# A change to a kernel

A Trainium2 kernel in raw Bass. Each change is traced through the code before it is run; then its result is given, and at the end why.

## The inputs

The reference program's inputs, by name, type and shape:

~~~text
L0_attn_x: float32 [4, 512, 256]
L0_attn_Wx: float32 [512, 256]
L0_attn_Wz: float32 [512, 256]
L0_attn_WB: float32 [8192, 256]
L0_attn_WC: float32 [8192, 256]
L0_attn_Wdt: float32 [64, 256]
L0_attn_Wlam: float32 [64, 256]
L0_attn_Wth: float32 [4096, 256]
L0_attn_A_log: float32 [64]
L0_attn_Bn_w: float32 [128]
L0_attn_Cn_w: float32 [128]
L0_attn_B_bias: float32 [64, 128]
L0_attn_C_bias: float32 [64, 128]
L0_attn_Wout: float32 [256, 512]
L0_ffn_Wr: float32 [64, 256]
L0_ffn_Wg: float32 [64, 256, 96]
L0_ffn_Wu: float32 [64, 256, 96]
L0_ffn_Wd: float32 [64, 96, 256]
~~~

## The kernel

This version passes the check below. Parts that the changes do not touch are left out, as marked.

~~~python
# ... lines 1 to 4 stand in the diff
F32 = mybir.dt.float32
F32R = mybir.dt.float32r
I32, U32 = mybir.dt.int32, mybir.dt.uint32
ALU = mybir.AluOpType
ACT = mybir.ActivationFunctionType
AX_X = mybir.AxisListType.X
P = 128
BATCH, SEQ, D = 4, 512, 256
SG = 2
KD = D // P
# ... lines 15 to 17 left out
NH2 = BATCH // SG
NBK = 2 * NE
# ... lines 20 to 22 left out
NH, HP, NS = 64, 8, 128
NP = NH // 2
CL = 64
NC = SEQ // CL
DIN = NH * HP
KI = DIN // P
UN = 4
PW = 2 * HP
ROWW = 2 * SEQ + 32 * NC
BCW, THW = 4 * KD * P, KD * P
ATW = BCW + THW
# ... lines 34 to 36 left out
class Signal:
    def __init__(self, every, ctx, nc, name, ahead=0, unit=1):
        self.sem, self.first, self.unit = ctx.enter_context(nc.semaphore(name)), 1 + ahead, unit
        every.append(self)
    def at(self, n):
        return n * self.unit + self.first
# ... lines 43 to 50 left out
def build(nc, x_in, w_gu, w_down, w_router, w_att, w_x, w_z, w_dtl, w_dth, a_log, w_out, bias_in, norm_w_in,
          rank_in, ident_in, cst_in, out):
    with ExitStack() as ctx:
        signals = []
        def ev(name, ahead=0):
            return Signal(signals, ctx, nc, name, ahead)
        def arr(name):
            return Signal(signals, ctx, nc, name, unit=16)
        def soft(name):
            return Signal(signals, ctx, nc, name, ahead=-1, unit=16)
        def sb_in(c):
            return lambda name, shape, dt=F32: c.enter_context(nc.sbuf_tensor(name, shape, dt))
        bank = [ctx.enter_context(nc.psum_tensor(f"bank{i}", [P, SEQ], F32)) for i in range(8)]
        sb = sb_in(ctx)
        xs = sb("xs", [P, BATCH, KD, SEQ])
# ... lines 66 to 82 left out
        before, every = sb("before", [P, P], F32R), sb("every", [P, P], F32R)
        col = sb("col", [P, 2])
        with ExitStack() as ffn_ctx:
            sb = sb_in(ffn_ctx)
# ... lines 87 to 107 left out
            with ExitStack() as route_ctx:
                sb = sb_in(route_ctx)
                xn1, xc1, sq1 = (sb(n, [P, KD, SEQ]) for n in ("xn1", "xc1", "sq1"))
# ... lines 111 to 119 stand in the diff
        sb = sb_in(attn_ctx)
        xbc = [sb(f"xbc{i}", [P, 4, SEQ]) for i in range(4)]
# ... lines 122 to 136 left out
        dt_bc, al_bc = ([sb(f"{n}{i}", [P, SEQ]) for i in range(2)] for n in ("dt_bc", "al_bc"))
# ... lines 138 to 143 stand in the diff
        wdtl_sb = xbc[2][:, 0, 0:KD * 2 * NH].rearrange("p (k n) -> p k n", k=KD)
# ... lines 145 to 169 left out
        row_dram = nc.dram_tensor("row_dram", [NP, 2, ROWW], F32, kind="Internal").ap()
        rr_dram = [nc.dram_tensor(f"rr_dram{i}", [8, SEQ], F32, kind="Internal").ap() for i in range(2)]
        a_const, a_x = arr("a_const"), arr("a_x")
        a_wgu, a_out = arr("a_wgu"), arr("a_out")
        a_zf, a_sc = [arr(f"a_zf{i}") for i in range(NH2)], [soft(f"a_sc{i}") for i in range(NH2)]
        a_xg, a_wd, a_ys = ([arr(f"{n}{i}") for i in range(c)] for n, c in (("a_xg", NXG), ("a_wd", NWD), ("a_ys", NYS)))
        a_yk = [soft(f"a_yk{i}") for i in range(TOPK)]
        e_init, e_phase = ev("e_init"), ev("e_phase")
        e_mean, e_xc, e_sq, e_var, e_std, e_rstd, e_xn, e_xh, e_xl = (
            ev(n) for n in "e_mean e_xc e_sq e_var e_std e_rstd e_xn e_xh e_xl".split())
        e_lg, e_sub, e_ex, e_chain, e_mask, e_rank, e_tc, e_row = (
            ev(n) for n in "e_lg e_sub e_ex e_chain e_mask e_rank e_tc e_row".split())
        e_idx, e_owner, e_w8, e_xtT, e_xt = (ev(n) for n in "e_idx e_owner e_w8 e_xtT e_xt".split())
# ... lines 183 to 190 stand in the diff
            e.wait_ge(e_phase.sem, e_phase.at(5 * (n + 1)))
            e.nop(nofuse=True)
        def stream(s):
            if isinstance(s, int):
                return lambda k: xs[:, s, k, :]
            return lambda k: xs[:, bass.ds(s, 1), k, :].rearrange("p a t -> p (a t)")
        e_rb = ev("e_rb")
        LN_TILES = [(xc, sq, xn, xh, xl, std, rstd, bank[2], bank[3]),
                    (xc1, sq1, xn1, None, None, std1, rstd1, bank[4], bank[5])]
        def layernorm_pe(e, r, streams):
            runs = [(r + i, x) + LN_TILES[i] for i, x in enumerate(streams)]
            for r, x, xc, sq, xn, h, l, std, rstd, mb, vb in runs:
                for k in range(KD):
                    ins = e.matmul(mb[:, :], mean_w[:, :], x(k), start=k == 0, stop=k == KD - 1)
                ins.then_inc(e_mean.sem, 1)
            for r, x, xc, sq, xn, h, l, std, rstd, mb, vb in runs:
                e.wait_ge(e_sq.sem, e_sq.at(r + 1))
                for t in range(TT):
                    for k in range(KD):
                        ins = e.matmul(vb[:, t:t + 1], sq[:, k, t * P:(t + 1) * P], mean_w[:, 0:1], start=k == 0, stop=k == KD - 1)
                ins.then_inc(e_var.sem, 1)
            for r, x, xc, sq, xn, h, l, std, rstd, mb, vb in runs:
                e.wait_ge(e_rstd.sem, e_rstd.at(r + 1))
                for t in range(TT):
                    ins = e.matmul(mb[:, t * P:(t + 1) * P], rstd[:, t:t + 1].to_broadcast([P, P]), ident[:, :], start=True, stop=True)
                ins.then_inc(e_rb.sem, 1)
        def layernorm_dve(e, r, streams, b=None):
            runs = [(r + i, x) + LN_TILES[i] for i, x in enumerate(streams)]
            for r, x, xc, sq, xn, h, l, std, rstd, mb, vb in runs:
                e.wait_ge(e_mean.sem, e_mean.at(r + 1))
                for k in range(KD):
                    ins = e.tensor_tensor(xc[:, k, :], x(k), mb[:, :], ALU.subtract)
                ins.then_inc(e_xc.sem, 1)
            for r, x, xc, sq, xn, h, l, std, rstd, mb, vb in runs:
                e.wait_ge(e_std.sem, e_std.at(r + 1))
                e.reciprocal(rstd[:, :], std[:, :]).then_inc(e_rstd.sem, 1)
            for r, x, xc, sq, xn, h, l, std, rstd, mb, vb in runs:
                e.wait_ge(e_rb.sem, e_rb.at(r + 1))
                for k in range(KD):
                    e.tensor_tensor(xn[:, k, 0:SEQ], xc[:, k, :], mb[:, :], ALU.mult).then_inc(e_xn.sem, 1)
            for r, x, xc, sq, xn, h, l, std, rstd, mb, vb in runs if b is not None else ():
                for k in range(KD):
                    e.wait_ge(e_xh.sem, e_xh.at(KD * b + k + 1))
                    e.tensor_tensor(l[:, k, :], xn[:, k, 0:SEQ], h[:, k, :].bitcast(F32), ALU.subtract).then_inc(e_xl.sem, 1)
        def layernorm_act(e, r, streams, b=None):
            runs = [(r + i, x) + LN_TILES[i] for i, x in enumerate(streams)]
            for r, x, xc, sq, xn, h, l, std, rstd, mb, vb in runs:
                e.wait_ge(e_xc.sem, e_xc.at(r + 1))
                e.activation(sq[:, :, :], xc[:, :, :], ACT.Square).then_inc(e_sq.sem, 1)
            for r, x, xc, sq, xn, h, l, std, rstd, mb, vb in runs:
                e.wait_ge(e_var.sem, e_var.at(r + 1))
                e.activation(std[:, :], vb[:, 0:TT], ACT.Sqrt, bias=eps_ln[:, 0:1]).then_inc(e_std.sem, 1)
            for r, x, xc, sq, xn, h, l, std, rstd, mb, vb in runs if b is not None else ():
                for k in range(KD):
                    e.wait_ge(e_xn.sem, e_xn.at(KD * r + k + 1))
                    e.activation(h[:, k, :], xn[:, k, 0:SEQ], ACT.Copy).then_inc(e_xh.sem, 1)
# ... lines 247 to 251 left out
        half_streams = lambda h: [stream(h * SG + s) for s in range(SG)]
        per_half = lambda a, h, n: a[:, h * n:h * n + n] if isinstance(h, int) else a[:, bass.ds(h * n, n)]
        def route_pe(e, g, h, r):
            e.wait_ge(e_xt.sem, e_xt.at(4 * g))
            e.wait_ge(e_owner.sem, e_owner.at(g))
            layernorm_pe(e, r, half_streams(h))
            for s in range(SG):
                x = (xn, xn1)[s]
                e.wait_ge(e_xn.sem, e_xn.at(KD * (r + s + 1)))
# ... lines 261 to 290 left out
        def route_dve(e, g, h, r):
# ... lines 292 to 304 left out
            e.tensor_tensor(lg[:, :, :], logits, wide(lmax), ALU.subtract).then_inc(e_sub.sem, 1)
# ... lines 306 to 349 left out
            e.nop(nofuse=True).then_inc(e_w8.sem, 1)
# ... lines 351 to 353 left out
        def scatter_pool(e, g, t):
# ... lines 355 to 359 left out
            for k in range(TOPK):
# ... lines 361 to 363 left out
                e.indirect_dma_start(xd[h], bass.IndirectOffsetOnAxis(idx[:, c:c + 1], 0), xt[:, h * RT + t, :], None).then_inc(a_sc[h].sem, 16)
        def gather_pool(e, g, t):
# ... lines 366 to 370 left out
            for k in range(TOPK):
                c = (h * RT + t) * TOPK + k
                e.wait_ge(e_cm.sem, e_cm.at((g * RT + t - 1) * TOPK + k + 1 if g + t else 0))
                e.indirect_dma_start(yk[:, k, :], None, yd[h], bass.IndirectOffsetOnAxis(idx[:, c:c + 1], 0)).then_inc(a_yk[k].sem, 16)
# ... lines 375 to 396 left out
        LB = NH2 * NBK
# ... lines 398 to 448 left out
        def blocks_act(e, c):
# ... lines 450 to 456 left out
            for n in range(LB):
                if n + 1 < LB:
# ... lines 459 to 463 left out
        def blocks_dve(e, c):
            B = c * LB
# ... lines 466 to 481 left out
            for n in range(LB + 2):
                if n < LB:
                    hidden(n)
                if 0 <= n - 1 < LB:
# ... lines 486 to 489 left out
                if n >= NBK + LATE and n % 2 == 1 and n < LB:
# ... lines 491 to 498 left out
        def blocks_sp(e, c):
            B = c * LB
# ... lines 501 to 510 left out
            def load_down(n, v):
                if B + n >= NWD:
                    e.wait_ge(e_dn.sem, e_dn.at(B + n - NWD + 1))
                e.dma_start(wd[n % NWD][:, :], w_down[bass.ds(v, 1), :, :].rearrange("a i d -> (a i) d")).then_inc(a_wd[n % NWD].sem, 16)
# ... lines 515 to 527 left out
            for n in range(LB + 4):
                if n + 2 < LB:
                    if n % 4 == 2:
                        v = owners(n + 2)
                    load_down(n + 2, v[(n + 2) % 4])
                if n % 4 == 2 and n >= 6:
# ... lines 534 to 561 stand in the diff
            blocks_pe(e, c)
            for t in range(RT):
                token_pe(e, NH2 * c + 1, t)
        def ffn_act(e, c, r):
            with e.Fori(0, NH2) as h:
                route_act(e, h + NH2 * c, h, h * SG + r)
            blocks_act(e, c)
        def ffn_dve(e, c, r):
            with e.Fori(0, NH2) as h:
# ... lines 571 to 576 left out
        def ffn_pool(e, c):
            for t in range(RT):
# ... lines 579 to 590 stand in the diff
            for i in range(4):
                n = slice(i * NE // 4, (i + 1) * NE // 4)
                e.dma_start(wgu[:, n], w_gu[:, n]).then_inc(a_wgu.sem, 16)
# ... lines 594 to 603 stand in the diff
                dst = xd[h].rearrange("(p b) d -> p (b d)", p=P)[:, i * n * D:(i + 1) * n * D]
                src = xg[2][:, 0:w, :].rearrange("p a d -> p (a d)").unsqueeze(1).to_broadcast([P, n // w, w * D])
                e.dma_start(dst.rearrange("p (b d) -> p b d", d=w * D), src).then_inc(a_zf[h].sem, 16)
        a_r1, a_r2, a_roww = arr("a_r1"), arr("a_r2"), arr("a_roww")
        a_rr = [arr(f"a_rr{i}") for i in range(2)]
# ... lines 609 to 614 stand in the diff
        e_t, e_R, e_D, e_xw, e_xp = ev("e_t", 6), ev("e_R"), ev("e_D"), ev("e_xw"), ev("e_xp")
        e_G, e_M, e_bte, e_bt = ev("e_G"), ev("e_M", 1), ev("e_bte"), ev("e_bt", 4)
        e_S, e_sm, e_H, e_Y, e_yev = ev("e_S", 1), ev("e_sm"), ev("e_H", 2), ev("e_Y", 3), ev("e_yev")
        e_pj, e_X, e_sqs, e_ssm, e_sr = ev("e_pj", 4), ev("e_X", 2), ev("e_sqs", 2), ev("e_ssm", 2), ev("e_sr")
        e_rl, e_p1, e_p2, e_p3, e_p4, e_p5, e_pc = (ev(n) for n in "e_rl e_p1 e_p2 e_p3 e_p4 e_p5 e_pc".split())
        e_z, e_sz, e_yT, e_gt, e_o = (ev(n) for n in "e_z e_sz e_yT e_gt e_o".split())
        W = [bank[4], bank[5], bank[6], bank[7]]
# ... lines 622 to 627 left out
        def prep_pe(e, b, r):
            def inner(t):
                for k in range(KD):
                    ins = e.matmul(xbanks[t][:, :], xn[:, k, t * P:(t + 1) * P], wx_sb[:, k, :], start=k == 0, stop=k == KD - 1)
                ins.then_inc(e_p2.sem, 1)
            e.wait_ge(a_aw.sem, a_aw.at(6 * (b + 1)))
            for k in range(KD):
                ins = e.matmul(W[0][0:NH, :], wdth_sb[:, k, :], xn[:, k, 0:SEQ], start=k == 0, stop=k == KD - 1)
            for s in range(2):
                for t in range(TT):
                    for k in range(KD):
                        ins = e.matmul(W[1 + s][:, t * P:(t + 1) * P], xn[:, k, t * P + s:(t + 1) * P + s], wdtl_sb[:, k, :],
# ... lines 640 to 650 stand in the diff
            ss_pe(e, b * NP + 1, 1)
            e.wait_ge(e_p4.sem, e_p4.at(b + 1))
            e.nop(nofuse=True)
            for k in range(NC):
# ... lines 655 to 661 stand in the diff
            for s in range(2):
                ins = e.activation(lamk[:, s], tail_of(s), ACT.Sigmoid)
            ins.then_inc(e_p3.sem, 1)
            for o, i in parts:
# ... lines 666 to 685 left out
            src = W[2][CL:P, :].rearrange("p (k a q) -> p k q a", k=NC, a=2)
            e.activation(decay_t[CL:P, :, :, :], src, ACT.Copy).then_inc(e_p3.sem, 1)
        PREP_STEPS = 12
        e_pd, e_pu, e_p6 = ev("e_pd"), ev("e_pu"), ev("e_p6")
# ... lines 690 to 694 left out
        def prep_dve(e, b):
# ... lines 696 to 707 left out
            for part in (hm, tm):
                ins = e.scalar_tensor_tensor(part(sp_e), part(sp_u), 1.0, part(sp_e), ALU.subtract, ALU.subtract)
# ... lines 710 to 712 left out
            for part in (hm, tm):
                ins = e.tensor_tensor(part(sp_l), part(sp_l), part(sp_e), ALU.subtract)
# ... lines 715 to 723 left out
            step(e.tensor_tensor(alpha, alpha, alpha0, ALU.subtract))
# ... lines 725 to 742 left out
            for t in range(TT):
                e.wait_ge(e_p2.sem, e_p2.at(TT * b + t + 1))
                src = xbanks[t][:, :].rearrange("p (n d) -> p n d", n=NH)
                ins = e.tensor_tensor(x1[:, :, t, :], src, wide(coef, t), ALU.mult)
            ins.then_inc(e_x12.sem, 1)
            e.wait_ge(e_x12.sem, e_x12.at(b + 1))
# ... lines 749 to 766 stand in the diff
            for a in range(2):
                r = slice(a * NP, (a + 1) * NP)
                e.dma_start(row_dram[:, a, 0:SEQ], hrow[r, 0:SEQ]).then_inc(a_roww.sem, 16)
                e.dma_start(row_dram[:, a, 2 * SEQ:ROWW], hrow[r, 2 * SEQ:ROWW]).then_inc(a_roww.sem, 16)
                for kp in range(2):
                    dst = row_dram[:, kp, SEQ + a * (SEQ // 2):SEQ + (a + 1) * (SEQ // 2)]
                    s4 = hrow[r, SEQ:2 * SEQ].rearrange("p (t k c) -> p t k c", t=TT, k=2)
                    e.dma_start(dst.rearrange("q (t c) -> q t c", t=TT), s4[:, :, kp, :]).then_inc(a_roww.sem, 16)
            e.wait_ge(a_roww.sem, a_roww.at(8 * (b + 1)))
            e.nop(nofuse=True)
            for m in range(2):
                dt_sp(e, m, m)
                al_sp(e, m, m)
                end_sp(e, m, m)
        def row_sp(e, dst, q, cols, sem):
            for a in range(2):
                src = row_dram[q] if isinstance(q, int) else row_dram[bass.ds(q, 1)].rearrange("a r w -> (a r) w")
                half = slice(CL * a, CL * a + CL)
                e.dma_start(dst[half, :], src[a:a + 1, cols].to_broadcast([CL, cols.stop - cols.start])).then_inc(sem, 16)
# ... lines 786 to 788 left out
            row_sp(e, al_bc[j % 2], q, slice(SEQ, 2 * SEQ), a_al[j % 2].sem)
# ... lines 790 to 796 stand in the diff
        def T_dve1(e, m, j, cnt):
            e.wait_ge(e_th.sem, e_th.at(m + 1))
            e.wait_ge(a_dt[j % 2].sem, a_dt[j % 2].at(2 * cnt))
# ... lines 800 to 803 left out
        def T_dve2(e, m, j):
# ... lines 805 to 807 left out
            e.scalar_tensor_tensor(nfr[:, :], W[2][:, :], MAGIC, cum[:, :], ALU.subtract, ALU.subtract).then_inc(e_nfr.sem, 1)
# ... lines 809 to 812 left out
        def T_act3(e, m, j):
# ... lines 814 to 816 left out
            e.activation(cs_sn[j % 2][:, 1, :], nfr[:, :], ACT.Sin, scale=-TWO_PI)
# ... lines 818 to 824 stand in the diff
                    e.wait_ge(e_X.sem, e_X.at(4 * m + i - 1))
                else:
                    e.wait_ge(e_sqs.sem, e_sqs.at(2 * m + i // 2))
                split_matmul(e, XBANK[i % 2][:, :], [(pair_w(wb[j % 2], i, k), xpair[k]) for k in range(KD)],
                             True, True).then_inc(e_pj.sem, 1)
        def ss_pe(e, m, j):
            if j % 2 == 0:
                e.wait_ge(e_sr.sem, e_sr.at(m // 2 if isinstance(m, int) else m >> 1))
# ... lines 833 to 837 left out
        def A_act(e, m, j, parts=range(4)):
            if parts[0] == 0:
                e.wait_ge(e_t.sem, e_t.at(2 * (m - 3)))
            for i in parts:
                e.wait_ge(e_pj.sem, e_pj.at(4 * m + i + 1))
# ... lines 843 to 861 left out
        e_rc = ev("e_rc")
        def R_sp(e, gm, par, cnt):
            e.wait_ge(e_sr.sem, e_sr.at(gm + 1))
            e.nop(nofuse=True)
            e.wait_ge(e_rc.sem, e_rc.at(gm))
            e.nop(nofuse=True)
            e.dma_start(rc_in[:, :], stdr.rearrange("r (c w) -> r c w", w=32)).then_inc(a_r1.sem, 16)
            e.wait_ge(e_rc.sem, e_rc.at(gm + 1))
            e.nop(nofuse=True)
            e.dma_start(rr_dram[par].rearrange("r (c w) -> (r c) w", w=32), rc[:, :]).then_inc(a_r2.sem, 16)
            e.wait_ge(a_r2.sem, a_r2.at(gm + 1))
            e.nop(nofuse=True)
            e.wait_ge(e_xcc.sem, e_xcc.at(2 * (gm - 1)))
            e.nop(nofuse=True)
            for a in range(2):
                src = rr_dram[par].rearrange("(g a) t -> a g t", a=2)[a:a + 1]
                e.dma_start(rr_bc[par][CL * a:CL * a + CL, :, :], src.to_broadcast([CL, 4, SEQ])).then_inc(a_rr[par].sem, 16)
        def F_dve1(e, n, j, cnt):
            e.wait_ge(e_X.sem, e_X.at(4 * (n + 1)))
            par = (j // 2) % 2
            if j % 2 == 0:
                e.wait_ge(a_rr[par].sem, a_rr[par].at(2 * cnt))
# ... lines 884 to 887 left out
        def F_dve2(e, n, j, cnt):
            p2, dk = j % 2, dks[j % 2]
            e.wait_ge(a_al[j % 2].sem, a_al[j % 2].at(2 * cnt))
# ... lines 891 to 939 left out
        def K1_pe(e, p, j, with_F, with_T):
# ... lines 941 to 952 left out
            for eo in range(2):
                if eo == 1:
                    e.wait_ge(e_nfr.sem, e_nfr.at(p + 1 + with_F + with_T))
                    e.nop(nofuse=True)
# ... lines 957 to 986 left out
        def K_dve2(e, p, j, cnt):
# ... lines 988 to 993 left out
            e.wait_ge(a_end[j % 4].sem, a_end[j % 4].at(2 * cnt))
# ... lines 995 to 1013 left out
        def Y_dve(e, p, q4, n, nfr_done):
            e.wait_ge(e_Y.sem, e_Y.at(p + 1))
            if isinstance(q4, int):
                dec, cols = decay_t[CL:P, :, q4:q4 + UN, :], slice(q4 * PW, (q4 + UN) * PW)
            else:
                dec, cols = decay_t[CL:P, :, bass.ds(q4, UN), :], bass.ds(q4 * PW, UN * PW)
# ... lines 1020 to 1027 left out
        e_ym = ev("e_ym")
        def in_turn(j, first, last):
            T = not (last and j == UN - 1)
            A = not last or j == 0
            SS = not last or j <= 1
            RG = j % 2 == 1 and not (last and j == 3)
            K = not (first and j == 0)
            return T, A, SS, RG, K
        def turn_pe(e, b, it, first, last):
            N, Q, NB = b * NP + it * UN, it * UN, NP // UN
# ... lines 1038 to 1047 stand in the diff
                    A_pe(e, n + 3, j + 3, ac, [0])
# ... lines 1049 to 1052 left out
                if A:
                    A_pe(e, n + 3, j + 3, ac, [1])
                if last and j >= 2:
# ... lines 1056 to 1058 left out
                if A:
                    A_pe(e, n + 3, j + 3, ac, [2])
                if K:
                    K2_pe(e, p, jp)
                if A:
                    A_pe(e, n + 3, j + 3, ac, [3])
        def turn_act(e, b, it, first, last):
            N, Q, NB = b * NP + it * UN, it * UN, NP // UN
            for j in range(UN):
                n, q, p, jp = N + j, Q + j, N + j - 1, (j - 1) % UN
                T, A, SS, RG, K = in_turn(j, first, last)
                gm = b * (NP // 2) + it * 2 + j // 2
# ... lines 1071 to 1083 left out
                if last and j >= 2:
# ... lines 1085 to 1087 left out
        def turn_pool(e, b, it, first, last):
            N, Q, NB = b * NP + it * UN, it * UN, NP // UN
            for j in range(UN):
                n, q, p, jp = N + j, Q + j, N + j - 1, (j - 1) % UN
                T, A, SS, RG, K = in_turn(j, first, last)
                gm = b * (NP // 2) + it * 2 + j // 2
# ... lines 1094 to 1099 stand in the diff
            N, Q, NB = b * NP + it * UN, it * UN, NP // UN
            for j in range(UN):
                n, q, p, jp = N + j, Q + j, N + j - 1, (j - 1) % UN
                T, A, SS, RG, K = in_turn(j, first, last)
                gm = b * (NP // 2) + it * 2 + j // 2
                if T:
                    T_dve1(e, n + 1, j + 1, b * (NP // 2) + it * 2 + (j + 1) // 2 + 1)
                if not (last and j >= 2):
                    A_dve(e, n + 2, [1])
                F_dve1(e, n, j, b * NB + it + 1)
                F_dve2(e, n, j, b * (NP // 2) + it * 2 + j // 2 + 1)
                if T:
                    T_dve2(e, n + 1, j + 1)
                if j == 1 and not first:
                    Y_dve(e, n - 2, q - 1 - UN, b * NB + it - 1, n + 1 + T)
                early = last and j >= 1
# ... lines 1116 to 1125 left out
                if K:
                    if last and j >= 2:
                        F_dve3(e, n, j, q, [1])
                    K_dve2(e, p, jp, b * NB + it + (j > 0))
                if not (last and j >= 2):
                    F_dve3(e, n, j, q, [1])
        def turn_sp(e, b, it, first, last):
            N, Q, NB = b * NP + it * UN, it * UN, NP // UN
            for j in range(UN):
# ... lines 1135 to 1140 stand in the diff
                    dt_sp(e, q + 2, j + 2)
                    e.wait_ge(e_H.sem, e_H.at(n - 1))
                    e.nop(nofuse=True)
                    end_sp(e, q + 2, j + 2)
# ... lines 1145 to 1157 stand in the diff
                    al_sp(e, q + 2, j + 2)
                if RG:
                    R_sp(e, gm + 1, (j // 2 + 1) % 2, b * NB + it + 1)
        def pairs_pe(e, b):
            N, NB, G = b * NP, NP // UN, b * (NP // 2)
# ... lines 1163 to 1169 stand in the diff
            turn_pe(e, b, NB - 1, False, True)
            p, j = N + NP - 1, UN - 1
            z_pe(e, b, 2)
            Y1_pe(e, p - 1, j - 1, 0)
            Y2_pe(e, p - 1, j - 1)
            K1_pe(e, p, j, False, False)
            K2_pe(e, p, j)
            z_pe(e, b, 3)
            Y1_pe(e, p, j, 0)
            Y2_pe(e, p, j)
        def pairs_act(e, b):
            N, NB, G = b * NP, NP // UN, b * (NP // 2)
            R_act(e, G)
            A_act(e, N + 2, 2)
            e.wait_ge(e_x12.sem, e_x12.at(b + 1))
            XP_act(e, N, 0, 0)
            T_act2(e, N, 0)
            T_act3(e, N, 0)
            turn_act(e, b, 0, True, False)
            with e.Fori(1, NB - 1) as it:
                turn_act(e, b, it, False, False)
            turn_act(e, b, NB - 1, False, True)
            p, j = N + NP - 1, UN - 1
            K_act(e, p, j)
            z_act(e, b, 2)
# ... lines 1195 to 1203 stand in the diff
            turn_pool(e, b, NB - 1, False, True)
        def pairs_dve(e, b):
            N, NB, G = b * NP, NP // UN, b * (NP // 2)
            A_dve(e, N + 2, [0])
            R_dve(e, G)
            T_dve1(e, N, 0, G + 1)
            T_dve2(e, N, 0)
            turn_dve(e, b, 0, True, False)
            with e.Fori(1, NB - 1) as it:
                turn_dve(e, b, it, False, False)
            turn_dve(e, b, NB - 1, False, True)
            p, j = N + NP - 1, UN - 1
            K_dve1(e, p, j)
            K_dve2(e, p, j, (b + 1) * NB)
            Y_dve(e, p, NP - UN, b * NB + NB - 1, N + NP)
        def pairs_sp(e, b):
            N, NB, G = b * NP, NP // UN, b * (NP // 2)
# ... lines 1221 to 1227 stand in the diff
            turn_sp(e, b, NB - 1, False, True)
            e.wait_ge(e_t.sem, e_t.at(2 * (N + NP - 3)))
# ... lines 1230 to 1235 stand in the diff
                e.wait_ge(e_sz.sem, e_sz.at(KI * b + f - 1))
# ... lines 1237 to 1243 left out
        def tail_pe(e, b):
            e.wait_ge(e_sz.sem, e_sz.at(KI * (b + 1)))
            e.wait_ge(e_yev.sem, e_yev.at((b + 1) * (NP // UN)))
            for f in range(KI):
                for t in range(TT):
                    ins = e.transpose(bank[f][:, t * P:(t + 1) * P], ysb[:, t, f * P:(f + 1) * P], ident[:, :])
                ins.then_inc(e_yT.sem, 1)
            e.wait_ge(e_gt.sem, e_gt.at(KI * (b + 1)))
            for m in range(KD):
                for f in range(KI):
                    ins = e.matmul(bank[4 + m][:, :], wo_sb[:, f, m * P:(m + 1) * P], gated[:, f, :], start=f == 0, stop=f == KI - 1)
                ins.then_inc(e_o.sem, 1)
        def tail_dve(e, b, s):
            e.wait_ge(e_Y.sem, e_Y.at((b + 1) * NP))
            for f in range(KI):
                e.wait_ge(e_sz.sem, e_sz.at(KI * b + f + 1))
                e.wait_ge(e_yT.sem, e_yT.at(KI * b + f + 1))
                e.tensor_tensor(gated[:, f, :], silu_z[f], bank[f][:, :], ALU.mult).then_inc(e_gt.sem, 1)
            for m in range(KD):
                e.wait_ge(e_o.sem, e_o.at(KD * b + m + 1))
                e.tensor_tensor(stream(s)(m), stream(s)(m), bank[4 + m][:, :], ALU.add)
        NCONST = 4
        LNF = NH2 * SG
        seq_of = lambda a, n: a[n:n + 1, :, :, :].rearrange("a p k t -> (a p) k t")
        block = ctx.enter_context(nc.Block())
        def start_signals(e, n):
            for v in signals[n::5]:
                if v.first:
                    e.sem_inc(v.sem, v.first)
        @block.tensor
        def _(e):
# ... lines 1275 to 1277 left out
            e.wait_ge(e_init.sem, e_init.at(3))
# ... lines 1279 to 1291 stand in the diff
        def _(e):
# ... lines 1293 to 1296 left out
            e.activation(col[:, :], rank_raw[:, 2 * P:], ACT.Copy).then_inc(e_init.sem, 1)
# ... lines 1298 to 1308 stand in the diff
        def _(e):
# ... lines 1310 to 1314 left out
            e.memset(half_pi[:, :], float(np.pi / 2))
# ... lines 1316 to 1324 stand in the diff
        def _(e):
            start_signals(e, 3)
            e.memset(xg[2][:, :, :], 0.0)
            e.memset(top[:, :, :], 0.0).then_inc(e_init.sem, 1)
# ... lines 1329 to 1341 stand in the diff
        def _(e):
# ... lines 1343 to 1348 left out
            for s in range(BATCH):
                e.dma_start(xs[:, s], seq_of(x_in, s)).then_inc(a_x.sem, 16)
            e.wait_ge(e_init.sem, e_init.at(3))
# ... lines 1352 to 1363 stand in the diff
                e.dma_start(seq_of(out, s), xs[:, s]).then_inc(a_out.sem, 16)
            e.wait_ge(a_out.sem, a_out.at(BATCH))
            end_phase(e, BATCH + 1)
def feature_major(w):
    return np.ascontiguousarray(w.reshape(-1, P, w.shape[1]).transpose(1, 0, 2))
def arrays_of(a):
    x = a["L0_attn_x"].transpose(0, 2, 1).reshape(BATCH, KD, P, SEQ).transpose(0, 2, 1, 3)
# ... lines 1371 to 1376 left out
    bc = np.concatenate([tiles(a["L0_attn_WB"], 2), tiles(a["L0_attn_WC"], 2)], axis=2).reshape(NP, P, BCW)
    th = tiles(a["L0_attn_Wth"], 1).reshape(NP, P, THW)
# ... lines 1379 to 1385 left out
    last = (p % CL == CL - 1).astype(np.float32)[:, None]
# ... lines 1387 to 1390 left out
    cst = np.concatenate([v.reshape(P, -1) for v in (shift, diag, last, head, chunk, one_hot)], axis=1)
    arrays = {
# ... lines 1393 to 1396 left out
        "w_att": np.concatenate([bc, th], axis=2),
# ... lines 1398 to 1410 left out
def kernel(**inputs):
    import concourse.bacc as bacc
    from concourse.bass_utils import run_bass_kernel_spmd
    arrays = arrays_of({k: np.asarray(v) for k, v in inputs.items()})
    nc = bacc.Bacc("TRN2", target_bir_lowering=False, num_devices=1)
    args = [nc.dram_tensor(n, v.shape, mybir.dt.from_np(v.dtype), kind="ExternalInput").ap() for n, v in arrays.items()]
    out = nc.dram_tensor("out_x", (BATCH, P, KD, SEQ), F32, kind="ExternalOutput").ap()
# ... lines 1418 to 1420 left out
    return np.ascontiguousarray(got.transpose(0, 3, 2, 1).reshape(BATCH, SEQ, D))
~~~

## The check

Each version is built for the chip and then run in the instruction-level simulator with its race detector on. The run must end, and the outputs must be finite and agree with the reference within bounds. A version can fail by a data race, a semaphore race, a deadlock, NaN or inf, wrong values, a read of memory that it has not written, or a refusal by the build. The simulator fills memory that was never written with NaN and refuses most reads of bytes that still belong to an earlier tile.

## Change 1, to the kernel above

~~~diff
--- before.py
+++ after.py
@@ -1,4 +1,4 @@
-from contextlib import ExitStack
+from contextlib import ExitStack, nullcontext
 import numpy as np
 import concourse.bass as bass
 from concourse import mybir
@@ -111,9 +111,6 @@
                 lg, ex, rest = (sb(n, [P, RT, NE]) for n in ("lg", "ex", "rest"))
                 comb = rest
                 chosen = sb("chosen", [P, RT, NE], F32R)
-            with ExitStack() as split_ctx:
-                sb = sb_in(split_ctx)
-                pw_raw, pw_hi = ([sb(f"{n}{i}", [P, ATW], d) for i in range(2)] for n, d in (("pw_raw", F32), ("pw_hi", F32R)))
         xd, yd = ([nc.dram_tensor(f"{n}{i}", [SLOTS, D], F32, kind="Internal").ap() for i in range(NH2)] for n in ("xd", "yd"))
         watt_dram = nc.dram_tensor("watt_dram", [NP, P, 2, ATW], F32R, kind="Internal").ap().bitcast(F32)
         attn_ctx = ctx
@@ -138,6 +135,7 @@
         end_bc = [sb(f"end_bc{i}", [P, 32 * NC]) for i in range(4)]
         rr_bc = [sb(f"rr_bc{i}", [P, 4, SEQ]) for i in range(2)]
         wb, th = ([sb(f"{n}{i}", [P, 2, w], F32R) for i in range(2)] for n, w in (("wb", BCW), ("th", THW)))
+        wb_raw, th_raw = sb("wb_raw", [P, BCW]), sb("th_raw", [P, THW])
         wx_sb = xbc[3][:, 0:KD, :]
         wz_sb = xbc[0][:, 0:KD, :]
         wo_sb = xbc[0][:, KD:, :].rearrange("p a b -> p (a b)").rearrange("p (f m) -> p f m", f=KI)
@@ -183,8 +181,6 @@
         e_xgT, e_xe, e_gu, e_sl, e_hh, e_hTm, e_hT, e_dn, e_ys = (
             ev(n) for n in "e_xgT e_xe e_gu e_sl e_hh e_hTm e_hT e_dn e_ys".split())
         e_cm, e_aT = ev("e_cm"), ev("e_aT")
-        a_praw, a_pst = [arr(f"a_praw{i}") for i in range(2)], [arr(f"a_pst{i}") for i in range(2)]
-        e_phi, e_plo = ev("e_phi"), ev("e_plo")
         e_xo = ev("e_xo")
         def end_phase(e, n):
             e.drain().then_inc(e_phase.sem, 1)
@@ -534,28 +530,6 @@
                     store_y(n // 4 - 1)
                 if n % 4 == 0 and n + 8 < LB:
                     load_x(n // 4 + 2)
-                if c == 0 and n < LB:
-                    q = n // 16 * 2
-                    if n % 16 == 2 and q > 0:
-                        presplit_store_sp(e, q - 2)
-                    if n % 16 == 6:
-                        presplit_load_sp(e, q)
-        def presplit_load_sp(e, q):
-            for i in range(2):
-                e.wait_ge(a_pst[i].sem, a_pst[i].at(q))
-                e.dma_start(pw_raw[i][:, :], w_att[q + i]).then_inc(a_praw[i].sem, 16)
-        def presplit_store_sp(e, q):
-            for i in range(2):
-                e.wait_ge(e_plo.sem, e_plo.at(q + i + 1))
-                e.dma_start(watt_dram[q + i, :, 0], pw_hi[i][:, :].bitcast(F32)).then_inc(a_pst[i].sem, 16)
-                e.dma_start(watt_dram[q + i, :, 1], pw_raw[i][:, :]).then_inc(a_pst[i].sem, 16)
-        def presplit_pool(e, q):
-            for i in range(2):
-                e.wait_ge(a_praw[i].sem, a_praw[i].at(q // 2 + 1))
-                e.wait_ge(a_pst[i].sem, a_pst[i].at(q))
-                e.tensor_copy(pw_hi[i][:, :], pw_raw[i][:, :]).then_inc(e_phi.sem, 1)
-                e.wait_ge(e_phi.sem, e_phi.at(q + i + 1))
-                e.tensor_tensor(pw_raw[i][:, :].bitcast(F32R), pw_raw[i][:, :], pw_hi[i][:, :].bitcast(F32), ALU.subtract).then_inc(e_plo.sem, 1)
         def ffn_pe(e, c, r):
             with e.Fori(0, NH2) as h:
                 route_pe(e, h + NH2 * c, h, h * SG + r)
@@ -579,12 +553,8 @@
                 scatter_pool(e, NH2 * c, t)
             for t in range(RT):
                 scatter_pool(e, NH2 * c + 1, t)
-                if c == 0:
-                    presplit_pool(e, 2 * t)
             for t in range(RT):
                 gather_pool(e, NH2 * c, t)
-                if c == 0:
-                    presplit_pool(e, NP // 2 + 2 * t)
             for t in range(RT):
                 gather_pool(e, NH2 * c + 1, t)
         def ffn_sp(e, c):
@@ -594,10 +564,6 @@
             if c == 0:
                 zero_fill_sp(e, 1, 1)
             blocks_sp(e, c)
-            if c == 0:
-                presplit_store_sp(e, NP - 2)
-                for i in range(2):
-                    e.wait_ge(a_pst[i].sem, a_pst[i].at(NP))
         def zero_fill_sp(e, h, w):
             n = SLOTS // P // 8
             for i in range(8):
@@ -609,6 +575,12 @@
         a_dt, a_al, a_end = [arr(f"a_dt{i}") for i in range(2)], [arr(f"a_al{i}") for i in range(2)], [arr(f"a_end{i}") for i in range(4)]
         a_wb, a_th = [arr(f"a_wb{i}") for i in range(2)], [arr(f"a_th{i}") for i in range(2)]
         a_aw, a_tw = arr("a_aw"), arr("a_tw")
+        a_wbr, a_thr = arr("a_wbr"), arr("a_thr")
+        a_wst, a_tst = [arr(f"a_wst{i}") for i in range(2)], [arr(f"a_tst{i}") for i in range(2)]
+        e_wbh, e_wbs, e_thh, e_ths = (ev(n) for n in "e_wbh e_wbs e_thh e_ths".split())
+        is_first = lambda b: isinstance(b, int) and b == 0
+        pair_of = lambda a, q: a[q] if isinstance(q, int) else a[bass.ds(q, 1)].rearrange(
+            "a p w -> (a p) w" if len(a.shape) == 3 else "a p h w -> (a p) h w")
         e_th, e_tu, e_cum = ev("e_th", 1), ev("e_tu"), ev("e_cum")
         e_rnd, e_nfr, e_afr, e_cs = ev("e_rnd"), ev("e_nfr"), ev("e_afr"), ev("e_cs")
         e_xb, e_xcc = ev("e_xb"), ev("e_xcc", 2)
@@ -640,11 +612,11 @@
                                        start=k == 0, stop=k == KD - 1)
             ins.then_inc(e_p1.sem, 1)
             e.wait_ge(e_xl.sem, e_xl.at(KD * (b + 1)))
-            A_pe(e, b * NP, 0, b * (NP // 2) + 1)
+            A_pe(e, b * NP, 0, None if is_first(b) else b * (NP // 2) + 1)
             inner(0)
             inner(1)
             ss_pe(e, b * NP, 0)
-            A_pe(e, b * NP + 1, 1, b * (NP // 2) + 1)
+            A_pe(e, b * NP + 1, 1, None if is_first(b) else b * (NP // 2) + 1)
             e.wait_ge(e_pd.sem, e_pd.at(b * PREP_STEPS + 3))
             inner(2)
             inner(3)
@@ -655,7 +627,7 @@
                 ins = e.matmul(W[2][CL:P, k * CL:(k + 1) * CL], dect[:, k * CL:(k + 1) * CL], ident[0:NH, 0:NH],
                                start=True, stop=True)
             ins.then_inc(e_p5.sem, 1)
-            A_pe(e, b * NP + 2, 2, b * (NP // 2) + 2)
+            A_pe(e, b * NP + 2, 2, None if is_first(b) else b * (NP // 2) + 2)
         def prep_act(e, b):
             e.wait_ge(e_p1.sem, e_p1.at(b + 1))
             parts = ((sp_e[0:NH, 0, :], W[0][0:NH, :]), (tok(sp_e, 1), steps_of(0)), (tok(sp_e, 2), steps_of(1)))
@@ -749,18 +721,75 @@
             e.memset(st_in, 0.0)
             e.memset(YB[CL:P, 0:CL], 0.0).then_inc(e_z0.sem, 1)
         e_x12, e_z0 = ev("e_x12"), ev("e_z0")
+        def wb_load_sp(e, b, q, j):
+            if is_first(b):
+                e.wait_ge(e_wbs.sem, e_wbs.at(q))
+                e.nop(nofuse=True)
+                e.dma_start(wb_raw[:, :], pair_of(w_att, q)[:, 0:BCW]).then_inc(a_wbr.sem, 16)
+            else:
+                e.dma_start(wb[j % 2][:, :, :].bitcast(F32), pair_of(watt_dram, q)[:, :, 0:BCW]).then_inc(a_wb[j % 2].sem, 16)
+        def th_load_sp(e, b, q, j):
+            if is_first(b):
+                e.wait_ge(e_ths.sem, e_ths.at(q))
+                e.nop(nofuse=True)
+                e.dma_start(th_raw[:, :], pair_of(w_att, q)[:, BCW:]).then_inc(a_thr.sem, 16)
+            else:
+                e.dma_start(th[j % 2][:, :, :].bitcast(F32), pair_of(watt_dram, q)[:, :, BCW:]).then_inc(a_th[j % 2].sem, 16)
+        def wb_store_sp(e, q, j):
+            e.wait_ge(e_wbs.sem, e_wbs.at(q + 1))
+            e.nop(nofuse=True)
+            e.dma_start(pair_of(watt_dram, q)[:, :, 0:BCW], wb[j % 2][:, :, :].bitcast(F32)).then_inc(a_wst[j % 2].sem, 16)
+        def th_store_sp(e, q, j):
+            e.wait_ge(e_ths.sem, e_ths.at(q + 1))
+            e.nop(nofuse=True)
+            e.dma_start(pair_of(watt_dram, q)[:, :, BCW:], th[j % 2][:, :, :].bitcast(F32)).then_inc(a_tst[j % 2].sem, 16)
+        def wb_split_pool(e, q, j, stored):
+            hi, lo = wb[j % 2][:, 0, :], wb[j % 2][:, 1, :]
+            e.wait_ge(a_wbr.sem, a_wbr.at(q + 1))
+            e.nop(nofuse=True)
+            if stored is not None:
+                e.wait_ge(e_pj.sem, e_pj.at(4 * (q - 1)))
+                e.nop(nofuse=True)
+                e.wait_ge(a_wst[j % 2].sem, a_wst[j % 2].at(stored))
+                e.nop(nofuse=True)
+            e.tensor_copy(hi, wb_raw[:, :]).then_inc(e_wbh.sem, 1)
+            e.wait_ge(e_wbh.sem, e_wbh.at(q + 1))
+            e.tensor_tensor(lo, wb_raw[:, :], hi.bitcast(F32), ALU.subtract).then_inc(e_wbs.sem, 1)
+        def th_split_pool(e, q, j, stored):
+            hi, lo = th[j % 2][:, 0, :], th[j % 2][:, 1, :]
+            e.wait_ge(a_thr.sem, a_thr.at(q + 1))
+            e.nop(nofuse=True)
+            if stored is not None:
+                e.wait_ge(e_th.sem, e_th.at(q - 1))
+                e.nop(nofuse=True)
+                e.wait_ge(a_tst[j % 2].sem, a_tst[j % 2].at(stored))
+                e.nop(nofuse=True)
+            e.tensor_copy(hi, th_raw[:, :]).then_inc(e_thh.sem, 1)
+            e.wait_ge(e_thh.sem, e_thh.at(q + 1))
+            e.tensor_tensor(lo, th_raw[:, :], hi.bitcast(F32), ALU.subtract).then_inc(e_ths.sem, 1)
         def attn_load_sp(e, b):
-            for s in range(2):
-                e.dma_start(th[s][:, :, :].bitcast(F32), watt_dram[s, :, :, BCW:]).then_inc(a_th[s].sem, 16)
-                e.dma_start(wb[s][:, :, :].bitcast(F32), watt_dram[s, :, :, 0:BCW]).then_inc(a_wb[s].sem, 16)
+            wb_load_sp(e, b, 0, 0)
+            th_load_sp(e, b, 0, 0)
             for dst, src in ((wx_sb, w_x), (wdtl_sb, w_dtl), (wdth_sb, w_dth),
                              (bias, bias_in), (norm_w, norm_w_in), (neg_a, a_log)):
                 e.dma_start(dst[:], src).then_inc(a_aw.sem, 16)
+            if is_first(b):
+                wb_store_sp(e, 0, 0)
+                th_store_sp(e, 0, 0)
+            wb_load_sp(e, b, 1, 1)
+            th_load_sp(e, b, 1, 1)
         def early_sp(e, b):
-            for i in range(2):
-                e.wait_ge(e_pj.sem, e_pj.at(4 * (b * NP + 1 + i)))
-                e.nop(nofuse=True)
-                e.dma_start(wb[i][:, :, :].bitcast(F32), watt_dram[2 + i, :, :, 0:BCW]).then_inc(a_wb[i].sem, 16)
+            if is_first(b):
+                wb_store_sp(e, 1, 1)
+                wb_load_sp(e, b, 2, 0)
+                th_store_sp(e, 1, 1)
+                wb_store_sp(e, 2, 0)
+                wb_load_sp(e, b, 3, 1)
+            else:
+                for i in range(2):
+                    e.wait_ge(e_pj.sem, e_pj.at(4 * (b * NP + 1 + i)))
+                    e.nop(nofuse=True)
+                    wb_load_sp(e, b, 2 + i, i)
         def prep_sp(e, b):
             e.wait_ge(e_p4.sem, e_p4.at(b + 1))
             e.nop(nofuse=True)
@@ -790,7 +819,10 @@
         def end_sp(e, q, j):
             row_sp(e, end_bc[j % 4], q, slice(2 * SEQ, ROWW), a_end[j % 4].sem)
         def T_pe(e, m, j, cnt):
-            e.wait_ge(a_th[j % 2].sem, a_th[j % 2].at(cnt))
+            if cnt is None:
+                e.wait_ge(e_ths.sem, e_ths.at(m + 1))
+            else:
+                e.wait_ge(a_th[j % 2].sem, a_th[j % 2].at(cnt))
             e.wait_ge(e_bt.sem, e_bt.at(2 * (m - 2)))
             e.wait_ge(e_nfr.sem, e_nfr.at(m))
             split_matmul(e, W[2][:, :], [(pair_w(th[j % 2], 0, k), xpair[k]) for k in range(KD)], True, True).then_inc(e_th.sem, 1)
@@ -818,7 +850,9 @@
             e.wait_ge(e_afr.sem, e_afr.at(m + 1))
             e.activation(cs_sn[j % 2][:, 0, :], afr[:, :], ACT.Sin, scale=-TWO_PI, bias=half_pi[:, 0:1]).then_inc(e_cs.sem, 1)
         def A_pe(e, m, j, cnt, parts=range(4)):
-            if parts[0] == 0:
+            if parts[0] == 0 and cnt is None:
+                e.wait_ge(e_wbs.sem, e_wbs.at(m + 1))
+            elif parts[0] == 0:
                 e.wait_ge(a_wb[j % 2].sem, a_wb[j % 2].at(cnt))
             for i in parts:
                 if i % 2 == 0:
@@ -1038,10 +1072,11 @@
             for j in range(UN):
                 n, q, p, jp = N + j, Q + j, N + j - 1, (j - 1) % UN
                 T, A, SS, RG, K = in_turn(j, first, last)
-                ac = b * (NP // 2) + it * 2 + (j + 3) // 2 + 1
+                ac = None if is_first(b) else b * (NP // 2) + it * 2 + (j + 3) // 2 + 1
+                tc = None if is_first(b) else b * (NP // 2) + it * 2 + (j + 1) // 2 + 1
                 Y = not (first and j < 2)
                 if T:
-                    T_pe(e, n + 1, j + 1, b * (NP // 2) + it * 2 + (j + 1) // 2 + 1)
+                    T_pe(e, n + 1, j + 1, tc)
                 if Y:
                     Y1_pe(e, n - 2, (j - 2) % UN, b * NB + it)
                 if A:
@@ -1094,6 +1129,10 @@
                 D_pool(e, n, j)
                 if T:
                     own_pool(e, n + 1, q + 1)
+                if is_first(b) and not last:
+                    wb_split_pool(e, q + 4, j, it * 2 + j // 2 + 2)
+                if is_first(b) and not (last and j >= 1):
+                    th_split_pool(e, q + 3, j + 1, it * 2 + (j + 1) // 2 + 1)
                 F_pool(e, n, j, [0])
                 F_pool(e, n, j, [1])
         def turn_dve(e, b, it, first, last):
@@ -1135,6 +1174,12 @@
                 n, q, p, jp = N + j, Q + j, N + j - 1, (j - 1) % UN
                 T, A, SS, RG, K = in_turn(j, first, last)
                 gm = b * (NP // 2) + it * 2 + j // 2
+                if is_first(b) and not (last and j >= 1):
+                    wb_store_sp(e, q + 3, j + 1)
+                if is_first(b) and not last:
+                    wb_load_sp(e, b, q + 4, j)
+                if is_first(b) and not (last and j >= 2):
+                    th_store_sp(e, q + 2, j)
                 if not (last and j >= 2):
                     e.wait_ge(e_tu.sem, e_tu.at(n + 1))
                     e.nop(nofuse=True)
@@ -1145,13 +1190,12 @@
                 if not (last and j >= 1):
                     e.wait_ge(e_th.sem, e_th.at(n + 2))
                     e.nop(nofuse=True)
-                    src = watt_dram[q + 3] if isinstance(q, int) else watt_dram[bass.ds(q + 3, 1)].rearrange("a p h w -> (a p) h w")
-                    e.dma_start(th[(j + 1) % 2][:, :, :].bitcast(F32), src[:, :, BCW:]).then_inc(a_th[(j + 1) % 2].sem, 16)
+                    th_load_sp(e, b, q + 3, j + 1)
                 if not last:
                     e.wait_ge(e_pj.sem, e_pj.at(4 * (n + 3)))
                     e.nop(nofuse=True)
-                    src = watt_dram[q + 4] if isinstance(q, int) else watt_dram[bass.ds(q + 4, 1)].rearrange("a p h w -> (a p) h w")
-                    e.dma_start(wb[j % 2][:, :, :].bitcast(F32), src[:, :, 0:BCW]).then_inc(a_wb[j % 2].sem, 16)
+                    if not is_first(b):
+                        wb_load_sp(e, b, q + 4, j)
                 if not (last and j >= 2):
                     e.wait_ge(e_D.sem, e_D.at(n + 1))
                     e.nop(nofuse=True)
@@ -1163,7 +1207,7 @@
             e.wait_ge(e_p3.sem, e_p3.at(2 * b + 2))
             e.wait_ge(e_x12.sem, e_x12.at(b + 1))
             e.wait_ge(e_z0.sem, e_z0.at(b + 1))
-            T_pe(e, N, 0, G + 1)
+            T_pe(e, N, 0, None if is_first(b) else G + 1)
             turn_pe(e, b, 0, True, False)
             with e.Fori(1, NB - 1) as it:
                 turn_pe(e, b, it, False, False)
@@ -1195,9 +1239,17 @@
             z_act(e, b, 3)
         def pairs_pool(e, b):
             N, NB, G = b * NP, NP // UN, b * (NP // 2)
+            if is_first(b):
+                for i in range(2):
+                    wb_split_pool(e, i, i, None)
+                    th_split_pool(e, i, i, None)
+                for i in range(2):
+                    wb_split_pool(e, 2 + i, i, 1)
             e.wait_ge(e_x12.sem, e_x12.at(b + 1))
             e.nop(nofuse=True)
             own_pool(e, N, 0)
+            if is_first(b):
+                th_split_pool(e, 2, 0, 1)
             turn_pool(e, b, 0, True, False)
             with e.Fori(1, NB - 1) as it:
                 turn_pool(e, b, it, False, False)
@@ -1221,7 +1273,7 @@
             R_sp(e, G, 0, b * NB + 1)
             e.wait_ge(e_th.sem, e_th.at(N + 1))
             e.nop(nofuse=True)
-            e.dma_start(th[0][:, :, :].bitcast(F32), watt_dram[2, :, :, BCW:]).then_inc(a_th[0].sem, 16)
+            th_load_sp(e, b, 2, 0)
             turn_sp(e, b, 0, True, False)
             with e.Fori(1, NB - 1) as it:
                 turn_sp(e, b, it, False, False)
@@ -1230,6 +1282,10 @@
             e.nop(nofuse=True)
             e.dma_start(wz_sb, w_z).then_inc(a_tw.sem, 16)
             e.dma_start(wo_sb, w_out).then_inc(a_tw.sem, 16)
+            if is_first(b):
+                for i in range(2):
+                    e.wait_ge(a_wst[i].sem, a_wst[i].at(NP // 2))
+                    e.wait_ge(a_tst[i].sem, a_tst[i].at(NP // 2))
         def z_pe(e, b, f):
             e.wait_ge(a_tw.sem, a_tw.at(2 * (b + 1)))
             if f >= 2:
@@ -1279,13 +1335,14 @@
             e.wait_ge(a_x.sem, a_x.at(BATCH))
             ffn_pe(e, 0, 0)
             end_phase(e, 0)
-            with e.Fori(0, BATCH) as b:
-                layernorm_pe(e, b + LNF, [stream(b)])
-                e.wait_ge(e_xn.sem, e_xn.at(KD * (b + LNF + 1)))
-                prep_pe(e, b, b + LNF)
-                pairs_pe(e, b)
-                tail_pe(e, b)
-                end_phase(e, b + 1)
+            for first in (True, False):
+                with (nullcontext(0) if first else e.Fori(1, BATCH)) as b:
+                    layernorm_pe(e, b + LNF, [stream(b)])
+                    e.wait_ge(e_xn.sem, e_xn.at(KD * (b + LNF + 1)))
+                    prep_pe(e, b, b + LNF)
+                    pairs_pe(e, b)
+                    tail_pe(e, b)
+                    end_phase(e, b + 1)
             ffn_pe(e, 1, LNF + BATCH)
             end_phase(e, BATCH + 1)
         @block.scalar
@@ -1298,11 +1355,12 @@
             e.wait_ge(e_init.sem, e_init.at(3))
             ffn_act(e, 0, 0)
             end_phase(e, 0)
-            with e.Fori(0, BATCH) as b:
-                layernorm_act(e, b + LNF, [stream(b)], b)
-                prep_act(e, b)
-                pairs_act(e, b)
-                end_phase(e, b + 1)
+            for first in (True, False):
+                with (nullcontext(0) if first else e.Fori(1, BATCH)) as b:
+                    layernorm_act(e, b + LNF, [stream(b)], b)
+                    prep_act(e, b)
+                    pairs_act(e, b)
+                    end_phase(e, b + 1)
             ffn_act(e, 1, LNF + BATCH)
             end_phase(e, BATCH + 1)
         @block.gpsimd
@@ -1316,9 +1374,10 @@
             e.memset(eps_ln[:, :], EPS_LN).then_inc(e_init.sem, 1)
             ffn_pool(e, 0)
             end_phase(e, 0)
-            with e.Fori(0, BATCH) as b:
-                pairs_pool(e, b)
-                end_phase(e, b + 1)
+            for first in (True, False):
+                with (nullcontext(0) if first else e.Fori(1, BATCH)) as b:
+                    pairs_pool(e, b)
+                    end_phase(e, b + 1)
             ffn_pool(e, 1)
             end_phase(e, BATCH + 1)
         @block.vector
@@ -1329,13 +1388,14 @@
             e.wait_ge(e_init.sem, e_init.at(3))
             ffn_dve(e, 0, 0)
             end_phase(e, 0)
-            with e.Fori(0, BATCH) as b:
-                layernorm_dve(e, b + LNF, [stream(b)], b)
-                e.wait_ge(a_aw.sem, a_aw.at(6 * (b + 1)))
-                prep_dve(e, b)
-                pairs_dve(e, b)
-                tail_dve(e, b, b)
-                end_phase(e, b + 1)
+            for first in (True, False):
+                with (nullcontext(0) if first else e.Fori(1, BATCH)) as b:
+                    layernorm_dve(e, b + LNF, [stream(b)], b)
+                    e.wait_ge(a_aw.sem, a_aw.at(6 * (b + 1)))
+                    prep_dve(e, b)
+                    pairs_dve(e, b)
+                    tail_dve(e, b, b)
+                    end_phase(e, b + 1)
             ffn_dve(e, 1, LNF + BATCH)
             end_phase(e, BATCH + 1)
         @block.sync
@@ -1352,12 +1412,13 @@
             zero_fill_sp(e, 0, 4)
             ffn_sp(e, 0)
             end_phase(e, 0)
-            with e.Fori(0, BATCH) as b:
-                attn_load_sp(e, b)
-                early_sp(e, b)
-                prep_sp(e, b)
-                pairs_sp(e, b)
-                end_phase(e, b + 1)
+            for first in (True, False):
+                with (nullcontext(0) if first else e.Fori(1, BATCH)) as b:
+                    attn_load_sp(e, b)
+                    early_sp(e, b)
+                    prep_sp(e, b)
+                    pairs_sp(e, b)
+                    end_phase(e, b + 1)
             ffn_sp(e, 1)
             for s in range(BATCH):
                 e.wait_ge(e_xo.sem, e_xo.at(NH2 * RT + (s // SG * SG + SG) * TT))
~~~

### Trace

1. Hunks in order.
- Import: `nullcontext` is added.
- SBUF: `split_ctx` with `pw_raw`, `pw_hi` goes; `wb_raw` (BCW = 4·2·128 = 1024 words) and `th_raw` (256 words) come into the attention space.
- Signals: `a_praw`, `a_pst`, `e_phi`, `e_plo` go; `a_wbr`, `a_thr`, `a_wst`, `a_tst`, `e_wbh`, `e_wbs`, `e_thh`, `e_ths` come.
- FFN: the presplit functions and calls go from SP and Pool.
- `prep_pe`, `turn_pe`, `pairs_pe`: the count passed to `A_pe` and `T_pe` becomes `None` for b = 0.
- New functions: `wb_load_sp`, `th_load_sp`, the two stores and the two Pool splits; `attn_load_sp` and `early_sp` are rebuilt on them.
- `T_pe`, `A_pe`: for `None` they wait on `e_ths` or `e_wbs`.
- `turn_pool`, `turn_sp`, `pairs_pool`, `pairs_sp`: splits, stores and loads are added for b = 0.
- Five engine programs: b = 0 is a Python int, followed by `Fori(1, BATCH)`.

2. Space. The attention space grows by 4096 + 1024 = 5120 bytes per partition. Many allocations are left out, so no total can be formed. Ten semaphores replace six; the full count is not printed either.

3. Removed waits. The final `a_pst[i].at(NP)` wait ordered the `watt_dram` stores before the attention reads. Its replacement is at the end of `pairs_sp` for b = 0: `a_wst[i].at(NP // 2)` and `a_tst[i].at(NP // 2)`, 16 each. Stores of wb: 0, 1, 2 from `attn_load_sp` and `early_sp`, then `q + 3` for q = 0..28, which gives 3..31. That is 32, 16 per parity. Stores of th: 0, 1, then `q + 2` for q = 0..29, giving 2..31, also 16 per parity. These waits then precede `end_phase`, so the DRAM reads of b = 1 come after landed data.

4. Raw buffer reuse for b = 0. `wb_load_sp(q)` waits `e_wbs.at(q)`, meaning the second Pool operation of split q−1 has completed. The split waits `a_wbr.at(q + 1)` = 16(q+1)+1, all q+1 loads. Only one load is in flight on that semaphore, so the Trainium skill's warning about two DMAs sharing a semaphore does not bite. `th_raw` has the same shape with `e_ths` and `a_thr`.

5. Overwriting wb on Pool. At n = 0, `wb_split_pool(q + 4 = 4, 0, 2)` waits `e_pj.at(12)`, so A of pairs 0..2 is done, and `a_wst[0].at(2)`, stores 0 and 2. At n = 1 the argument is 0+0+2 = 2: stores 1 and 3. At n = 2 it is 3: stores 0, 2, 4. At it = 3, j = 1 (n = 13) it is 6+0+2 = 8: odd stores 1..15, eight. The last call, n = 27 (it = 6, j = 3), asks 12+1+2 = 15: odd stores 1..29, fifteen. These agree.

6. Overwriting th. n = 0: `th_split_pool(3, 1, 1)` waits `e_th.at(2)` (T of pairs 0 and 1) and store 1. n = 3: argument 0+2+1 = 3, even stores 0, 2, 4. Last, n = 28: 14+0+1 = 15, odd stores 1..29, fifteen. The second Pool operation waits on `e_wbh` or `e_thh`; the Trainium skill calls for such a wait when one Pool instruction reads what another core wrote, and here the wait is present in any case.

7. Could b = 0 lock up in its preamble? Pool needs `e_pj.at(4)` for split 2, given by `A_pe` of pair 0, which needs `e_wbs.at(1)`, given by split 0, which needs load 0, the first SP instruction of the phase. SP's `wb_store_sp(2)` waits split 2; split 3 needs pair 1's A and store 1, already issued. `th_split_pool(2, 0, 1)` needs `th_load_sp(2)`, issued in `pairs_sp` after `e_th.at(1)` and before the turn. SP turn 0 then finds `th_store_sp(2)` satisfiable. Inside turn n, split n+3 of th awaits `T_pe(n + 1)`, which is first in `turn_pe`. No cycle appears in the printed lines; the bodies of `D_pool` and `own_pool` are left out.

8. Operands: Pool copies and subtracts SBUF F32 into SBUF F32R, as `presplit_pool` did; no PSUM operand. `pair_of` gives [P, w] or [P, 2, w], matching both sides of each DMA.

9. Counts for b ≥ 1. `A_pe` for a count waits `a_wb[j % 2].at(cnt)`, where `cnt` in `prep_pe` is `b * (NP // 2) + 1`. NP = 32, so for b = 1 it is 17, and the required value is 17·16+1 = 273. Which instructions increment `a_wb[0]`? Only the `else` branch of `wb_load_sp`: `.then_inc(a_wb[j % 2].sem, 16)`. During b = 0 the first branch runs and increments `a_wbr`. Stores increment `a_wst`. So b = 0 gives `a_wb` nothing, where the earlier version gave 16 loads per parity.

10. Does anything compensate? `a_wb` is made by `arr`, starting value 1, with no `ahead`. `end_phase` is drain, increment, wait, nop; it adds nothing to other signals. The `Fori(1, BATCH)` register starts at 1 and the printed expression is not reduced by one. Printed lines hold no other increment of `a_wb`.

11. Values at b = 1: SP runs `wb_load_sp(b, 0, 0)`, taking `a_wb[0]` to 17, and `wb_load_sp(b, 1, 1)`, taking `a_wb[1]` to 17. `early_sp` then waits `e_pj.at(4 * (b * NP + 1))`, which needs `A_pe` of pair 32. That `A_pe` needs `a_wb[0]` ≥ 273. PE waits for SP, SP for PE. Even all 16 loads of b = 1 would leave 257, below 273. `T_pe` has the same flaw with `G + 1` = 17 on `a_th[0]`.

12. Forecast. Batch 0 looks ordered: the riskiest new access there, Pool overwriting wb, is closed by the `e_pj` and `a_wst` waits. Batch 1 stops on every schedule at the first `A_pe` of `prep_pe`, because its counts include 16 loads that batch 0 no longer signals on `a_wb` and `a_th`. Space remains a lesser unknown. A deadlock is expected.

Verdict before the run: it deadlocks (chance of passing: 3 in 100).

### Result

The version deadlocked.

~~~text
DeadlockException: Deadlock detected!
simulate(): machine quiescent with 8 timeline(s) still parked — deadlock:
  Core 0: SP waits for PE, PE waits for SP.
  The program has branches, so an instruction said to be still to come may never run.
  Core 0: SP is stuck at I-37544 (EventSemaphore, just before kernel.py:730): e_pj (Sem215) is 133 and must be >= 137. PE I-9352 (Matmult, kernel.py:47) would add 1, but comes 6 instructions after I-41165, where PE is stuck; 47 more instructions would add to it.
  Core 0: PE is stuck at I-41165 (FusedRegOps, just before kernel.py:47): a_wb0 (Sem176) is 17 and must be >= 273. SP I-37525 (DMACopy, kernel.py:730) adds 16 on each pass of its loop, and SP is stuck in that loop at I-37544; 5 more instructions would add to it.
  Core 0: ACT is stuck at I-21090 (Activation, kernel.py:877): e_pj (Sem215) is 133 and must be >= 134. PE I-9352 (Matmult, kernel.py:47) would add 1, but comes 6 instructions after I-41165, where PE is stuck; 47 more instructions would add to it.
  Core 0: DVE is stuck at I-30308 (TensorScalarPtr, kernel.py:677): e_pc (Sem226) is 8 and must be >= 9. ACT I-21075 (Activation, kernel.py:638) adds 1 on each pass of its loop, and ACT is stuck in that loop at I-21090; 5 more instructions would add to it.
  Core 0: PL is stuck at I-25132 (EventSemaphore, just before kernel.py:960): e_x12 (Sem235) is 2 and must be >= 3. DVE I-30438 (TensorTensor, kernel.py:718) would add 1, but comes 58
~~~

## Trying a fix

Steps 9 to 11 found this fault. The message shows `a_wb0` at 17 against 273, with SP waiting for `e_pj` 137 before its next load. Repair: subtract batch 0's 16 unsignalled loads inside `A_pe`, and likewise inside `T_pe` for `a_th`, which covers every caller.

~~~diff
--- before.py
+++ after.py
@@ -823,5 +823,5 @@
                 e.wait_ge(e_ths.sem, e_ths.at(m + 1))
             else:
-                e.wait_ge(a_th[j % 2].sem, a_th[j % 2].at(cnt))
+                e.wait_ge(a_th[j % 2].sem, a_th[j % 2].at(cnt - NP // 2))
             e.wait_ge(e_bt.sem, e_bt.at(2 * (m - 2)))
             e.wait_ge(e_nfr.sem, e_nfr.at(m))
@@ -854,5 +854,5 @@
                 e.wait_ge(e_wbs.sem, e_wbs.at(m + 1))
             elif parts[0] == 0:
-                e.wait_ge(a_wb[j % 2].sem, a_wb[j % 2].at(cnt))
+                e.wait_ge(a_wb[j % 2].sem, a_wb[j % 2].at(cnt - NP // 2))
             for i in parts:
                 if i % 2 == 0:
~~~

At b = 1 the first `A_pe` and `T_pe` now ask for 1·16+1 = 17, which the first load supplies. Each later batch adds 16 loads per parity to both signals, so counts stay exact. The patch takes no space and its subtraction stays nonnegative. Batch 0 already ran through. What remains open is whether the first reads of `watt_dram` in batch 1, or a left-out wait on these signals, hide a second fault; both look unlikely. Chance of passing: 90 in 100.

The patched version passed the check.

The run confirms that all batches now finish with outputs in bounds; the patched version was not run on a chip. The patch cures the fault: with 16 subtracted, each wait asks for exactly the loads that batches from 1 on signal. It adds no wait and gives up no part of the change. No other printed wait uses `a_wb` or `a_th`. The `T_pe` hunk was not tested alone.

## Why change 1 failed

The rule is that an absolute wait count must be one that its signal can reach, from its start value and its own increments, without the waiter having to pass first; it must also be high enough to cover the event that is awaited. The values come from the code, in `at` and the `then_inc` calls. Before the change the counts held because batch 0 also signalled `a_wb` and `a_th`, 16 times per parity each. These are plain semaphore waits, so a chip would hang too (not run).

The trace in hindsight. The forecast was right, and steps 9 to 11 decided it. The shortfall that step 11 also named on `a_th` is gone from the patched version through the subtraction in `T_pe`.

The result settles step 2's doubt: the kernel was built and simulated, so space and semaphores sufficed. Step 7's left-out `D_pool` and `own_pool` did not block batch 0, since the stop lies in batch 1. The patched version supports the batch 0 ordering of steps 4 to 6 and the DRAM handover of step 3, in the simulator only.

To carry over. When a first loop trip is peeled and its loads signal different semaphores, recompute every absolute wait count of the later trips that assumed the first trip's increments.
